# A change to a kernel

A Trainium2 kernel in raw Bass. Each change is traced through the code before it is run; then its result is given, and at the end why.

## The inputs

From the reference program:

~~~python
kernel_name = 'mk_metaformer_d4_conv_nchw256_r4_7619d2'
~~~

The reference program's inputs, by name, type and shape:

~~~text
x: float32 [16, 64, 24, 24]
L0_conv_w1: float32 [8, 64]
L0_conv_b1: float32 [8]
L0_conv_w2: float32 [64, 8]
L0_conv_b2: float32 [64]
L0_ffn_gate_w: float32 [64, 8]
L0_ffn_gate_b: float32 [8]
L0_ffn_W1: float32 [8, 64, 128]
L0_ffn_b1: float32 [8, 128]
L0_ffn_W2: float32 [8, 128, 64]
L0_ffn_b2: float32 [8, 64]
L1_conv_w1: float32 [8, 64]
L1_conv_b1: float32 [8]
L1_conv_w2: float32 [2, 128, 8]
L1_conv_b2: float32 [2, 128]
L1_ffn_Wr: float32 [64, 8]
L1_ffn_br: float32 [8]
L1_ffn_ln_g: float32 [8, 64]
L1_ffn_ln_b: float32 [8, 64]
L1_ffn_W1: float32 [8, 64, 256]
L1_ffn_b1: float32 [8, 256]
L1_ffn_W2: float32 [8, 256, 64]
L1_ffn_b2: float32 [8, 64]
L2_conv_w1: float32 [32, 64]
L2_conv_w2: float32 [64, 32]
L2_conv_w_enc: float32 [1, 64]
L2_conv_b_enc: float32 [1]
L2_ffn_router_w: float32 [8, 64]
L2_ffn_w1: float32 [8, 682, 64]
L2_ffn_w2: float32 [8, 64, 682]
L2_ffn_w3: float32 [8, 682, 64]
L3_conv_weight: float32 [64, 1, 3, 3]
L3_conv_bias: float32 [64]
L3_ffn_router_w: float32 [8, 64]
L3_ffn_w1: float32 [8, 682, 64]
L3_ffn_w2: float32 [8, 64, 682]
L3_ffn_w3: float32 [8, 682, 64]
~~~

## The kernel

This version passes the check below. Parts that the changes do not touch are left out, as marked.

~~~python
import numpy as np
import concourse.bass as bass
from concourse import mybir
from contextlib import ExitStack
FP32 = mybir.dt.float32
FP16 = mybir.dt.float16
I32 = mybir.dt.int32
ALU = mybir.AluOpType
ACT = mybir.ActivationFunctionType
AX = mybir.AxisListType
ds = bass.ds
B, C, HW = 16, 64, 24
PIX = HW * HW
P = 128
HALVES = 2
HB = B // HALVES
QS = HB // 2
NTOK = HB * PIX
NT = NTOK // P
QT = NT // 2
E, TOPK = 8, 2
ROWS = 256
SUB = ROWS // P
UNROLL = 4
JOIN = 1
TILES = -(-((TOPK * NTOK + E * (ROWS - 1)) // ROWS) // UNROLL) * UNROLL
WORD = 7
MAXE = -(-NTOK // ROWS)
AHEAD = 3
WSCALE = 16.0
RW = 2 * C + 2
H0, H1, H2 = 128, 256, 682
CH = 114
NCH = 6
HP = NCH * CH
SPLIT = 2
NSP, NFU = 2 * SPLIT, NCH - 2 * SPLIT
TBANK = 4
TB = [(b * TBANK, min(QT, (b + 1) * TBANK)) for b in range(-(-QT // TBANK))]
EPS_C, EPS_T = 1e-6, 1e-5
BIG = 1e30
_K = {}
_at = 0
for _n, _w in (("ident", P), ("tri", P), ("blk", P), ("i2", C), ("haar", QT * QS * 4), ("ind", QT * QS),
               ("mask", 2), ("e8", E), ("k4", 4), ("tile", TILES + WORD - UNROLL), ("thr", MAXE)):
    _K[_n] = (_at, _w)
    _at += _w
KCOLS = _at
def constants():
    k = np.zeros((P, KCOLS), np.float32)
    p = np.arange(P)
    def put(name, a):
        k[:, _K[name][0]:_K[name][0] + _K[name][1]] = np.asarray(a, np.float32).reshape(-1, _K[name][1])
# ... lines 54 to 63 left out
    put("haar", own[:, :, :, None] * sign[:, :, None, :])
    put("ind", own)
    put("mask", np.stack([p < P // 2, p >= P // 2], -1))
    put("e8", (E - np.arange(E))[None])
    put("k4", (4 - np.arange(4))[None])
    put("tile", np.arange(TILES + WORD - UNROLL)[None] - 1)
    put("thr", (np.arange(MAXE) * ROWS)[None])
    return k
_S = {}
# ... lines 73 to 78 left out
SCOLS = _at
def token_major(x):
    a = x.reshape(HALVES, 2, QS, C, PIX).transpose(0, 2, 4, 1, 3).reshape(HALVES, QT, P, 2 * C)
    return np.ascontiguousarray(a.transpose(0, 2, 1, 3).reshape(HALVES, P, NT * C))
def image_major(t):
    a = t.reshape(HALVES, P, QT, 2, C).transpose(0, 2, 1, 3, 4).reshape(HALVES, QS, PIX, 2, C)
    return np.ascontiguousarray(a.transpose(0, 3, 1, 4, 2).reshape(B, C, HW, HW))
def small_table(w):
    t = np.zeros((P, SCOLS), np.float32)
    def put(name, rows, cols, a):
        at = _S[name][0]
        t[rows, at + cols.start:at + cols.stop] = a
# ... lines 91 to 118 left out
def bias_table(w):
    ln = [np.concatenate([w[f"L1_ffn_ln_{n}"].T] * 2, 0) for n in ("g", "b")]
    b1 = [w["L0_ffn_b1"].T, w["L1_ffn_b1"].reshape(2 * E, P).T]
    b2 = [np.broadcast_to(w[f"L{l}_ffn_b2"].reshape(1, E * C), (P, E * C)) for l in (0, 1)]
    return np.ascontiguousarray(np.concatenate(b1 + ln + b2, 1))
def narrow_experts(w, l):
    up = np.concatenate([w[f"L{l}_ffn_W1"].transpose(1, 0, 2).reshape(C, -1)] * 2, 0)
    w2 = w[f"L{l}_ffn_W2"].reshape(E, -1, P, C).transpose(2, 0, 1, 3).reshape(P, -1)
    return np.ascontiguousarray(np.concatenate([up, w2], 1))
# ... lines 128 to 134 left out
    split = d[:NSP].transpose(1, 2, 0, 3).reshape(CH, E * NSP * C)
# ... lines 136 to 139 left out
    def __init__(self):
        self.n = {}
    def __call__(self, sem, by=1):
        self.n[id(sem)] = self.n.get(id(sem), 0) + by
        return self.n[id(sem)]
def program(nc, I, out):
    ctx = ExitStack()
    with ctx:
        def sb(name, shape, dt=FP32):
            return ctx.enter_context(nc.sbuf_tensor(name, shape, dt))
        def sem(name):
            return ctx.enter_context(nc.semaphore(name))
        rows_d = [nc.dram_tensor(f"rows_{h}", [TILES * ROWS, RW // 2], I32).ap() for h in range(HALVES)]
        y_d = [nc.dram_tensor(f"y_{h}", [TILES * ROWS, C], FP32).ap() for h in range(HALVES)]
        K = sb("K", [P, KCOLS])
        S = sb("S", [P, SCOLS])
        x = [sb(f"x{h}", [P, NT, C]) for h in range(HALVES)]
        xn = sb("xn", [P, NT, C])
        tmp = sb("tmp", [P, NT, C])
        rowsb = [sb(f"rowsb{h}", [P, NT, RW], FP16) for h in range(HALVES)]
# ... lines 160 to 185 left out
        NEID = TILES + WORD - UNROLL
# ... lines 187 to 189 left out
        eid = [sb(f"eid{h}", [1, TILES // UNROLL], I32) for h in range(HALVES)]
        pos = [sb(f"pos{h}", [P, TOPK, NT], I32) for h in range(HALVES)]
        gts = [sb(f"gts{h}", [P, TOPK, NT]) for h in range(HALVES)]
        mx = sb("mx", [P, 2, 4, C])
        srow = sb("srow", [1, 2, HB * C])
        nsW = sb("nsW", [P, QS, C])
        sm = sb("sm", [P, 64])
        mid = sb("mid", [P, QS])
        gate = sb("gate", [P, QS])
        par = sb("par", [P, 4, QS])
        gx = sb("gx", [P, 4 * QS * C])
        nsA, nsY, nsZ = (gx[:, k * QS * C:(k + 1) * QS * C].rearrange("p (s c) -> p s c", c=C) for k in (1, 2, 3))
        xs = [sb(f"xs{i}", [P, SUB * RW], FP16) for i in range(UNROLL)]
        xT = [sb(f"xT{i}", [P, ROWS], FP16) for i in range(UNROLL)]
        gt = [sb(f"gt{i}", [P, SUB]) for i in range(UNROLL)]
        act = [sb(f"act{i}", [P, 2 * ROWS]) for i in range(2)]
        hb = [sb(f"hb{i}", [P, 2 * ROWS]) for i in range(2)]
        prod = act + hb
        hl = [sb(f"hl{i}", [P, 4 * ROWS], FP16) for i in range(SPLIT)]
        hid = hb
        NARROW = {0: E * (H0 + C), 1: E * (H1 + 2 * C)}
        up_in = {0: stage[0][:, 0:E * H0], 1: stage[1][:, 0:E * H1]}
        w2_in = {0: stage[0][:, E * H0:NARROW[0]], 1: stage[1][:, E * H1:NARROW[1]]}
        hid_hl = [t[:, :] for t in hl] + [t[:, :].bitcast(FP16) for t in act]
        yb = [sb(f"yb{i}", [P, SUB * C]) for i in range(2)]
        ysb = [sb(f"ysb{i}", [P, SUB * C]) for i in range(UNROLL)]
        PW = HW + 2
        pad = w01[:, 0:2 * QS * PW * PW].bitcast(FP32).rearrange("p (s a b) -> p s a b", s=QS, a=PW)
        PB = [ctx.enter_context(nc.psum_tensor(f"bank{i}", [P, 512], FP32)) for i in range(8)]
        def kc(name, rows=P):
            return K[0:rows, _K[name][0]:_K[name][0] + _K[name][1]]
        def sc(name, p0=0, p1=P):
            return S[p0:p1, _S[name][0]:_S[name][0] + _S[name][1]]
        ident = kc("ident")
        PARTS = [(0, 4 * TBANK), (4 * TBANK, NT)]
        NP = len(PARTS)
        names = ("const_ld small_ld rows_zero x_ld0 x_ld1 dve_chain consts_done centred squared "
                 "var_ready std_ready xn_ready mixed_ready sums_ps rows_ready cov_ps diag_ready tr_ps normv_ready "
                 "norm_root ns_ready ns_ps col_ps v_ready hid_ps hid_ready gate_ps gate_ready gain_ps applied "
                 "pool_ps out4_ps out4_ready gate_wide par_ready band_ps band_ready z_ps z_ready t_ps t_done "
                 "split_hi logits_ps logit_shift exp_ready onehot_ready rank_ps pos_ready route_ready first_sent second_gate second_sent "
                 "first_added xT_ps xT_done h_ps s_ready hp_ready y_grp y_done "
                 "stage_ld0 stage_ld1 stage_used w_hi w_lo gelu_ready prod_ready hi_ready conv_done res_ps stored "
                 "bias_ld b_done l1b_ps w01_done table_zero").split()
        s = {n: sem(n) for n in names}
        xs_ld = [sem(f"xs_ld{i}") for i in range(UNROLL)]
        second_added = [sem(f"second_added{p}") for p in range(NP)]
        y_st = [sem(f"y_st{i}") for i in range(UNROLL)]
        block = ctx.enter_context(nc.Block())
        NL = 4
        PIECES, UPW = 5, E // 2 * HP
        NZERO = HALVES * -(-(TILES * ROWS // P * RW) // (NT * RW))
        G = [1, 1, 3, 3]
        order = [(l, h) for l in range(NL) for h in range(HALVES)]
        def n_of(l, h):
            return l * HALVES + h
        def group_base(l, h):
            return sum(G[a] * TILES for a, b in order[:n_of(l, h)])
        def tile_base(l, h):
            return n_of(l, h) * TILES
        LOOPS = TILES // UNROLL
        assert (LOOPS - 2) % JOIN == 0
        def experts(eng, h, i, tiles=range(-1, WORD - 1)):
            w = eng.value_load(eid[h][0:1, ds(i, 1)], min_val=0, max_val=E ** WORD - 1)
            return {k: eng.snap((w >> (3 * (k + 1))) & (E - 1), min_val=0, max_val=E - 1) for k in tiles}
        def middle(eng, body):
            with eng.Fori(0, (LOOPS - 2) // JOIN) as i:
                for j in range(JOIN):
                    body(i * JOIN + (j + 1))
        def split_base(l, h):
            return (n_of(l, h) - n_of(2, 0)) * TILES * SPLIT
        def hold(k, g):
            return prod[g if g < SPLIT else SPLIT + k % 2]
        def wait_from(eng, semaphore, value):
            if not isinstance(value, int) or value > 0:
                eng.wait_ge(semaphore, value)
        def pieces(q, s4):
            m = s4 // 2
            if s4 % 2 == 0:
                return [xn[:, 2 * (9 * m + t) + q, :] for t in range(4)] + [mx[:, 0, 2 * m + q, :]]
            return [mx[:, 1, 2 * m + q, :]] + [xn[:, 2 * (9 * m + 5 + t) + q, :] for t in range(4)]
        def pair(t, j):
            return t[:, 2 * j:2 * j + 2, :].rearrange("p q c -> p (q c)")
        def words(h):
            return rowsb[h][:, :, :].rearrange("p t c -> p (t c)").bitcast(I32)
        def gate_column(h):
            return words(h).bitcast(FP32).rearrange("p (t c) -> p t c", c=RW // 2)[:, :, RW // 2 - 1]
        def gain_view(v):
            m, k = divmod(v, 3)
            t0 = 9 * m + (0, 4, 5)[k]
            return t0, t0 + (4, 1, 4)[k]
        NV = 6
        GAIN_BANKS = [(6, 7), (0, 1), (2, 3), (4, 5)]
        @block.sync
        def _(sp):
# ... lines 285 to 292 left out
            def load_stage(l, pieces):
                for k in pieces:
                    if l == 2 and k < 2:
                        sp.wait_ge(s["stage_used"], k + 1)
                    else:
                        sp.wait_ge(s["w_lo"], (l - 2) * PIECES + max(k - 1, 0))
                    if k < 4:
                        dst, src = stage[k % 2][:, 0:UPW], I[f"up{l}"][:, k * UPW:(k + 1) * UPW]
                    else:
                        dst, src = stage[k % 2][0:CH, 0:E * NCH * C], I[f"down{l}"]
                    sp.dma_start(dst, src).then_inc(s[f"stage_ld{k % 2}"], 16)
            load_stage(2, range(2))
            def moe(l, h):
                n, tb = n_of(l, h), tile_base(l, h)
                ahead = AHEAD if l < 2 else 2
                def load(t, i, k):
                    r = (k + t) % UNROLL
                    wait_from(sp, s["xT_done"], i * UNROLL + (tb + k + t - UNROLL + 1))
                    sp.dma_start(xs[r][:, :].bitcast(I32), rows_d[h][ds((i * UNROLL + (k + t)) * ROWS, ROWS), :].rearrange(
                        "(p s) c -> p (s c)", s=SUB)).then_inc(xs_ld[r], 16)
                def store(i, k):
                    sp.wait_ge(s["y_done"], i * UNROLL + (tb + k + 1))
                    sp.dma_start(y_d[h][ds((i * UNROLL + k) * ROWS, ROWS), :].rearrange(
                        "(p s) c -> p (s c)", s=SUB), ysb[k][:, :]).then_inc(y_st[k], 16)
                sp.wait_ge(s["first_sent"], 16 * NT * (n + 1))
                sp.wait_ge(s["second_sent"], 16 * NT * (n + 1))
                for k in range(UNROLL):
                    load(0, 0, k)
                for k in range(ahead):
                    load(UNROLL, 0, k)
                def body(i, first=False, last=False):
                    for k in range(UNROLL):
                        if not (last and k + ahead >= UNROLL):
                            load(UNROLL + ahead, i, k)
                        if k > 0:
                            store(i, k - 1)
                        elif not first:
                            store(i - 1, UNROLL - 1)
                body(0, first=True)
                with sp.Fori(1, LOOPS - 2) as i:
                    body(i)
                body(LOOPS - 2, last=True)
                for k in range(UNROLL + 1):
                    store(*divmod((LOOPS - 1) * UNROLL - 1 + k, UNROLL))
            for l in range(NL):
                if l == 3:
                    load_stage(3, range(1, 5))
                for h in range(HALVES):
                    moe(l, h)
                if l == 0:
                    load_stage(2, range(2, 5))
                    load_stage(3, range(1))
            for h in range(HALVES):
                for p, (t0, t1) in enumerate(PARTS):
                    sp.wait_ge(second_added[p], 16 * (t1 - t0) * (n_of(NL - 1, h) + 1))
                    sp.dma_start(out[h].rearrange("p (t c) -> p t c", c=C)[:, t0:t1, :], x[h][:, t0:t1, :]
                                 ).then_inc(s["stored"], 16)
            sp.wait_ge(s["stored"], 16 * NP * HALVES)
        @block.gpsimd
        def _(pool):
            pool.memset(rowsb[0][:, :, :], 0.0).then_inc(s["rows_zero"], 1)
            pool.memset(onef[:, :], 1.0).then_inc(s["rows_zero"], 1)
            pool.wait_ge(s["rows_zero"], 2)
            for h in range(HALVES):
                pool.wait_ge(s[f"x_ld{h}"], 16)
            for h in range(HALVES):
                flat = rows_d[h].rearrange("(p r) c -> p (r c)", p=P)
                per = TILES * ROWS // P * (RW // 2)
                for a in range(0, per, NT * RW // 2):
                    w = min(NT * RW // 2, per - a)
                    pool.dma_start(flat[:, a:a + w], words(0)[:, 0:w]).then_inc(s["table_zero"], 16)
            pool.wait_ge(s["table_zero"], 16 * NZERO)
            def scatter(l, h):
                n = n_of(l, h)
                pool.wait_ge(s["pos_ready"], n + 1)
                for j in range(NT):
                    pool.indirect_dma_start(rows_d[h], bass.IndirectOffsetOnAxis(pos[h][:, 0, j:j + 1], 0),
                                            words(h)[:, j * RW // 2:(j + 1) * RW // 2], None).then_inc(s["first_sent"], 16)
                pool.wait_ge(s["first_sent"], 16 * NT * (n + 1))
                pool.tensor_copy(gate_column(h), gts[h][:, 1, :]).then_inc(s["second_gate"], 1)
                pool.wait_ge(s["second_gate"], n + 1)
                for j in range(NT):
                    pool.indirect_dma_start(rows_d[h], bass.IndirectOffsetOnAxis(pos[h][:, 1, j:j + 1], 0),
                                            words(h)[:, j * RW // 2:(j + 1) * RW // 2], None).then_inc(s["second_sent"], 16)
            def gather(l, h):
                n = n_of(l, h)
                for k in range(UNROLL):
                    pool.wait_ge(y_st[k], 16 * LOOPS * (n + 1))
                for j in range(NT):
                    pool.indirect_dma_start(x[h][:, j, :], None, y_d[h], bass.IndirectOffsetOnAxis(pos[h][:, 0, j:j + 1], 0),
                                            compute_op=ALU.add).then_inc(s["first_added"], 16)
                pool.wait_ge(s["first_added"], 16 * NT * (n + 1))
                for p, (t0, t1) in enumerate(PARTS):
                    for j in range(t0, t1):
                        pool.indirect_dma_start(x[h][:, j, :], None, y_d[h], bass.IndirectOffsetOnAxis(pos[h][:, 1, j:j + 1], 0),
                                                compute_op=ALU.add).then_inc(second_added[p], 16)
            for l in range(NL):
                for h in range(HALVES):
                    scatter(l, h)
                for h in range(HALVES):
                    gather(l, h)
        @block.scalar
        def _(a):
            turn = Turn()
            def ln():
                for t0, t1 in PARTS:
                    a.wait_ge(s["centred"], turn(s["centred"]))
                    a.activation(tmp[:, t0:t1, :], xn[:, t0:t1, :], ACT.Square).then_inc(s["squared"], 1)
                a.wait_ge(s["var_ready"], turn(s["var_ready"]))
                a.activation(st[:, 3, :], st[:, 2, :], ACT.Sqrt).then_inc(s["std_ready"], 1)
# ... lines 403 to 430 left out
            def prep(l, h):
                ln()
                if n_of(l, h) == 0:
                    a.wait_ge(s["small_ld"], 16)
                conv(l)
                ln()
                for p, (t0, t1) in enumerate(PARTS):
                    a.wait_ge(s["xn_ready"], 2 * NP * n_of(l, h) + NP + p + 1)
                    a.activation(rowsb[h][:, t0:t1, 0:C], xn[:, t0:t1, :], ACT.Copy).then_inc(s["split_hi"], 1)
                a.wait_ge(s["logit_shift"], turn(s["logit_shift"]))
                a.activation(ex[:, :], ex[:, :], ACT.Exp).then_inc(s["exp_ready"], 1)
            def wprep(l):
                if l == 3:
                    a.wait_ge(s["y_done"], tile_base(3, 0))
                for k in range(PIECES):
                    a.wait_ge(s[f"stage_ld{k % 2}"], 16 * turn(s[f"stage_ld{k % 2}"]))
                    if k < 4:
                        dst = (gA, uA)[k // 2][:, k % 2 * UPW:(k % 2 + 1) * UPW]
                        src = stage[k % 2][:, 0:UPW]
                    else:
                        dst = dV[:, :, 0, :]
                        src = stage[0][0:CH, 0:E * NSP * C].rearrange("p (k c) -> p k c", c=C)
                    a.activation(dst, src, ACT.Copy, scale=WSCALE).then_inc(s["w_hi"], 1)
# ... lines 454 to 456 left out
                def body(i):
                    es = experts(a, h, i, range(UNROLL))
                    for k in range(UNROLL):
                        v = i * UNROLL + (gb + k)
                        a.wait_ge(s["h_ps"], v + 1)
                        wait_from(a, s["hp_ready"], v - 1)
                        wait_from(a, s["y_grp"], v - 3)
                        for c in range(chunks):
                            o = slice(c * ROWS, (c + 1) * ROWS)
                            b1 = b1T[l][:, ds(es[k] * chunks + c, 1)]
                            for dst in (hid[k % 2], hid_hl[k]):
                                ins = a.activation(dst[:, o], PB[k][:, o], ACT.Gelu, scale=1.0 / WSCALE, bias=b1)
                        ins.then_inc(s["gelu_ready"], 1)
# ... lines 470 to 472 left out
            def moe23(l, h):
# ... lines 474 to 485 left out
                def high(i, k, g):
                    w = i * (UNROLL * G[l]) + (gb + k * G[l] + g)
                    a.wait_ge(s["prod_ready"], w + 1 - g0)
                    a.wait_ge(s["y_grp"], w + 1 - G[l])
                    a.activation(hl[g][0:CH, 0:2 * ROWS], hold(k, g)[0:CH, :], ACT.Copy).then_inc(s["hi_ready"], 1)
                def take(i, k, t):
                    r = (k + t) % UNROLL
                    a.wait_ge(s["xT_ps"], i * UNROLL + (tb + k + t + 1))
                    a.wait_ge(s["y_done"], i * UNROLL + (tb + k + t - UNROLL + 1))
                    gv = xs[r][:, :].bitcast(FP32).rearrange("p (s c) -> p s c", s=SUB)[:, :, RW // 2 - 1]
                    a.activation(gt[r][:, :], gv, ACT.Copy, scale=1.0 / WSCALE ** 2)
                    a.activation(xT[r][:, :], PB[6 + r % 2][:, :].bitcast(FP16)[:, 0:ROWS], ACT.Copy
                                 ).then_inc(s["xT_done"], 1)
                def body(i, last=False):
                    for k in range(UNROLL):
                        for g in range(G[l]):
                            silu(i, k, g)
                            if g > 0:
                                high(i, k, g - 1)
                            if g == 1 and not (last and k + 2 >= UNROLL):
                                take(i, k, 2)
# ... lines 507 to 533 left out
        def _(v):
            turn = Turn()
            def link(ins):
                ins.then_inc(s["dve_chain"], 1)
                v.wait_ge(s["dve_chain"], turn(s["dve_chain"]))
            def bc(ap, m):
                return ap.unsqueeze(2).broadcast_to([ap.shape[0], ap.shape[1], m])
            def bt(ap, m):
                return ap.unsqueeze(1).broadcast_to([ap.shape[0], m, ap.shape[1]])
            def ln(xh, eps, added=None):
                for p, (t0, t1) in enumerate(PARTS):
                    if isinstance(added, str):
                        v.wait_ge(s[added], 16)
                    elif added is not None:
                        v.wait_ge(second_added[p], 16 * (t1 - t0) * (added + 1))
                    link(v.tensor_reduce(st[:, 0, t0:t1], xh[:, t0:t1, :], AX.X, ALU.add))
                    link(v.tensor_scalar(st[:, 1, t0:t1], st[:, 0, t0:t1], 1.0 / C, None, ALU.mult))
                    v.tensor_tensor(xn[:, t0:t1, :], xh[:, t0:t1, :], bc(st[:, 1, t0:t1], C), ALU.subtract
                                    ).then_inc(s["centred"], 1)
                for t0, t1 in PARTS:
                    v.wait_ge(s["squared"], turn(s["squared"]))
                    ins = v.tensor_reduce(st[:, 0, t0:t1], tmp[:, t0:t1, :], AX.X, ALU.add)
                link(ins)
                v.tensor_scalar(st[:, 2, :], st[:, 0, :], 1.0 / C, eps, ALU.mult, ALU.add).then_inc(s["var_ready"], 1)
                v.wait_ge(s["std_ready"], turn(s["std_ready"]))
                link(v.reciprocal(st[:, 4, :], st[:, 3, :]))
                link(v.tensor_tensor(st[:, 5, :], st[:, 4, :], st[:, 4, :], ALU.mult))
                link(v.tensor_tensor(st[:, 5, :], st[:, 5, :], st[:, 2, :], ALU.mult))
                link(v.tensor_scalar(st[:, 5, :], st[:, 5, :], -0.5, 1.5, ALU.mult, ALU.add))
                link(v.tensor_tensor(st[:, 4, :], st[:, 4, :], st[:, 5, :], ALU.mult))
                for t0, t1 in PARTS:
                    v.tensor_tensor(xn[:, t0:t1, :], xn[:, t0:t1, :], bc(st[:, 4, t0:t1], C), ALU.mult
                                    ).then_inc(s["xn_ready"], 1)
                v.wait_ge(s["xn_ready"], turn(s["xn_ready"], NP))
# ... lines 568 to 644 left out
                def sk(c):
                    return sm[:, c:c + 16].rearrange("p (s k) -> p s k", k=4)
                link(v.tensor_reduce(sm[:, 32:36], sk(16), AX.X, ALU.max))
                link(v.tensor_tensor(sk(36), sk(16), bc(sm[:, 32:36], 4), ALU.is_equal))
                link(v.tensor_tensor(sk(36), sk(36), bt(kc("k4"), QS), ALU.mult))
# ... lines 650 to 658 left out
            def t_count(k):
                t_seen[0] += k
                return t_seen[0]
            def tr_out(dst_flat):
                for b, (j0, j1) in enumerate(TB):
                    v.wait_ge(s["t_ps"], turn(s["t_ps"]))
                    v.tensor_copy(dst_flat[:, j0 * P:j1 * P], PB[b][:, 0:(j1 - j0) * P]).then_inc(s["t_done"], 1)
# ... lines 666 to 693 left out
            def top(src, mask, m):
                link(v.tensor_tensor(eq[:, :, :], src, bc(m, E), ALU.is_equal))
                link(v.tensor_tensor(eq[:, :, :], eq[:, :, :], bt(kc("e8"), NT), ALU.mult))
                link(v.tensor_reduce(st[:, 7, :], eq[:, :, :], AX.X, ALU.max))
                link(v.tensor_tensor(mask[:, :, :], eq[:, :, :], bc(st[:, 7, :], E), ALU.is_equal))
            def route(l, h):
# ... lines 700 to 717 left out
                v.tensor_tensor(ex[:, NT * E:], m2, m1, ALU.subtract).then_inc(s["logit_shift"], 1)
# ... lines 719 to 728 left out
                        link(v.tensor_scalar(st[:, 2, :], st[:, 2, :], 1e-9, None, ALU.add))
                    link(v.reciprocal(st[:, 3, :], st[:, 2, :]))
                    link(v.tensor_tensor(gts[h][:, :, :], gts[h][:, :, :], bt(st[:, 3, :], TOPK), ALU.mult))
                link(v.tensor_copy(gate_column(h), gts[h][:, 0, :]))
                v.wait_ge(s["rank_ps"], turn(s["rank_ps"]))
                rank = PB[6][:, 0:E * NT].rearrange("p (e t) -> p e t", e=E)
                cnt = PB[7][:, 0:E * NT].rearrange("p (e t) -> p e t", e=E)
# ... lines 736 to 742 left out
                link(v.tensor_tensor(cv, bc(r8[:, 0, :], MAXE), bt(kc("thr"), E), ALU.is_gt))
# ... lines 744 to 764 left out
                for k in reversed(range(WORD - 1)):
                    link(v.scalar_tensor_tensor(eidw, eidw, float(E), eidr[:, k:k + TILES - UNROLL + 1:UNROLL], ALU.mult, ALU.add))
                v.tensor_copy(eid[h][:, :], eidw).then_inc(s["route_ready"], 1)
            def prep(l, h):
                ln(x[h], EPS_C, n_of(l - 1, h) if l > 0 else f"x_ld{h}")
                (conv0, conv1, conv2, conv3)[l](x[h], h)
                if n_of(l, h) == 0:
                    v.wait_ge(s["table_zero"], 16 * NZERO)
                ln(x[h], EPS_T)
                route(l, h)
            def wprep():
                for k in range(PIECES):
                    v.wait_ge(s["w_hi"], turn(s["w_hi"]))
                    if k < 4:
                        hi, lo = ((gA, gB), (uA, uB))[k // 2]
                        at = slice(k % 2 * UPW, (k % 2 + 1) * UPW)
                        v.scalar_tensor_tensor(lo[:, at], stage[k % 2][:, 0:UPW], WSCALE, hi[:, at], ALU.mult, ALU.subtract
                                               ).then_inc(s["w_lo"], 1)
                    else:
                        src = stage[0][0:CH, 0:E * NSP * C].rearrange("p (k c) -> p k c", c=C)
                        v.scalar_tensor_tensor(dV[:, :, 1, :], src, WSCALE, dV[:, :, 0, :], ALU.mult, ALU.subtract)
                        v.tensor_scalar(dF[:, :], stage[0][0:CH, E * NSP * C:E * NCH * C], WSCALE, None, ALU.mult
                                        ).then_inc(s["w_lo"], 1)
            def moe(l, h):
                n, tb, gb = n_of(l, h), tile_base(l, h), group_base(l, h)
                def evict(i, k, e=None):
                    t = i * UNROLL + (tb + k)
                    v.wait_ge(s["y_grp"], i * (UNROLL * G[l]) + (gb + (k + 1) * G[l]))
                    wait_from(v, y_st[k], i * 16 + 16 * LOOPS * n)
                    wait_from(v, s["y_done"], t - 1)
                    y = yb[k % 2][:, :].rearrange("p (u c) -> p u c", u=SUB)
                    if l < 2:
                        src = PB[4 + k % 2][:, 0:SUB * C].rearrange("p (u c) -> p u c", u=SUB)
                        ins = v.tensor_tensor(y, src, bt(b2R[l][:, ds(e * C, C)], SUB), ALU.add)
                    else:
                        src = PB[4 + k % 2][:, 0:SUB * 2 * C].rearrange("p (u s c) -> p u c s", u=SUB, s=2)
                        ins = v.tensor_reduce(y, src, AX.X, ALU.add)
                    ins.then_inc(s["b_done"], 1)
                    v.wait_ge(s["b_done"], t + 2)
                    v.tensor_tensor(ysb[k][:, :].rearrange("p (u c) -> p u c", u=SUB), y, bc(gt[k][:, :], C), ALU.mult
                                    ).then_inc(s["y_done"], 1)
                def take(i, k, t):
                    r = (k + t) % UNROLL
                    v.wait_ge(s["xT_ps"], i * UNROLL + (tb + k + t + 1))
                    gv = xs[r][:, :].bitcast(FP32).rearrange("p (s c) -> p s c", s=SUB)[:, :, RW // 2 - 1]
                    if t == UNROLL - 1:
                        wait_from(v, s["y_done"], i * UNROLL + (tb + k))
                    v.tensor_scalar(gt[r][:, :], gv, 1.0 / WSCALE, None, ALU.mult)
                    v.tensor_copy(xT[r][:, :], PB[6 + r % 2][:, :].bitcast(FP16)[:, 0:ROWS]).then_inc(s["xT_done"], 1)
                def split(i, k):
                    v.wait_ge(s["gelu_ready"], i * UNROLL + (gb + k + 1))
                    w = (l + 1) * ROWS
                    p = hid_hl[k]
                    v.tensor_tensor(p[:, 2 * ROWS:2 * ROWS + w], hid[k % 2][:, 0:w], p[:, 0:w], ALU.subtract
                                    ).then_inc(s["hp_ready"], 1)
# ... lines 820 to 832 left out
                def product(i, k, g):
                    q = k * G[l] + g
                    p = hold(k, g)[0:CH, :]
                    v.wait_ge(s["s_ready"], i * (UNROLL * G[l]) + (gb + q + 1 - g0))
                    v.tensor_tensor(p, PB[2 + q % 2][0:CH, :], p, ALU.mult).then_inc(s["prod_ready"], 1)
                def low(i, k, g):
                    v.wait_ge(s["hi_ready"], i * (UNROLL * SPLIT) + (sb_ + k * SPLIT + g + 1))
                    v.tensor_tensor(hl[g][0:CH, 2 * ROWS:4 * ROWS], hold(k, g)[0:CH, :], hl[g][0:CH, 0:2 * ROWS], ALU.subtract
                                    ).then_inc(s["hp_ready"], 1)
# ... lines 842 to 894 left out
                    moe(l, h)
                if l == 0:
                    wprep()
        @block.tensor
        def _(pe):
            turn = Turn()
            def wait_part(n, norm, j):
                for p, (t0, _) in enumerate(PARTS):
                    if 2 * j == t0:
                        pe.wait_ge(s["xn_ready"], NP * (2 * n + norm) + p + 1)
            def transposes(src, sem_ps, n=None, norm=0):
                for b, (j0, j1) in enumerate(TB):
# ... lines 907 to 956 left out
            def hidden(c, hr):
                pe.wait_ge(s["v_ready"], turn(s["v_ready"]))
                pe.matmul(PB[4][0:hr, 0:QS], sc(f"{c}w1"), sm[:, 20:24], start=True, stop=True).then_inc(s["hid_ps"], 1)
                pe.wait_ge(s["hid_ready"], turn(s["hid_ready"]))
# ... lines 961 to 972 left out
            def gate_tail(c, hr):
                hidden(c, hr)
                pe.matmul(PB[5][:, 0:QS], sc(f"{c}w2", 0, hr), mid[0:hr, :], start=True, stop=True).then_inc(s["gate_ps"], 1)
                pe.wait_ge(s["gate_wide"], turn(s["gate_wide"]))
                spread(gate, 0)
            def sums(n, cols, w):
                for j in range(QT):
                    wait_part(n, 0, j)
                    ins = pe.matmul(PB[0][:, 0:w], pair(xn, j), kc(cols)[:, j * w:(j + 1) * w], start=(j == 0), stop=(j == QT - 1))
                return ins
# ... lines 983 to 992 left out
            def conv2(n):
                sums(n, "haar", QS * 4).then_inc(s["band_ps"], 1)
                pe.wait_ge(s["band_ready"], turn(s["band_ready"]))
                pe.matmul(PB[1][:, 0:16], wencb[:, :], sm[:, 0:16], start=True, stop=True).then_inc(s["z_ps"], 1)
                gate_tail("c2", C)
# ... lines 998 to 1003 left out
            def route(l, h):
                pe.wait_ge(s["applied"], n_of(l, h) + 1)
                transposes(lambda j: pair(xn, j), s["t_ps"], n_of(l, h), 1)
                flat = tmp[:, :, :].rearrange("p t c -> p (t c)")
                for b, (j0, j1) in enumerate(TB):
                    pe.wait_ge(s["t_done"], turn(s["t_done"]))
                    for j in range(j0, j1):
                        ins = pe.matmul(PB[5][:, j * 16:(j + 1) * 16], flat[:, j * P:(j + 1) * P], sc(f"r{l}"),
                                        start=True, stop=True)
                ins.then_inc(s["logits_ps"], 1)
                pe.wait_ge(s["onehot_ready"], turn(s["onehot_ready"]))
                pe.matmul(PB[6][:, 0:E * NT], tri16[:, :], mt[:, :], start=True, stop=True)
                pe.matmul(PB[7][:, 0:E * NT], one16[:, :], mt[:, :], start=True, stop=True).then_inc(s["rank_ps"], 1)
            def prep(l, h):
                n = n_of(l, h)
                if n > 0:
                    pe.wait_ge(s["route_ready"], n)
                if l == 0:
                    pe.wait_ge(s["xn_ready"], NP * (2 * n + 1))
                (conv0, conv1, conv2, conv3)[l](n)
                route(l, h)
# ... lines 1025 to 1155 left out
def kernel(**inputs):
# ... lines 1157 to 1166 left out
    for name, arr in arrays.items():
        aps[name] = nc.dram_tensor(name, arr.shape, mybir.dt.from_np(arr.dtype), kind="ExternalInput").ap()
    out = nc.dram_tensor("out", (HALVES, P, NT * C), FP32, kind="ExternalOutput").ap()
# ... lines 1170 to 1173 left out
~~~

## The check

Each version is built for the chip and then run in the instruction-level simulator with its race detector on. The run must end, and the outputs must be finite and agree with the reference within bounds. A version can fail by a data race, a semaphore race, a deadlock, NaN or inf, wrong values, a read of memory that it has not written, or a refusal by the build. The simulator fills memory that was never written with NaN and refuses most reads of bytes that still belong to an earlier tile. The race detector takes semaphore waits and drains, with what follows from them, as order. Queue order serves between TensorE's matmuls and transposes, except in the row-tile case below; on another engine it does not order a compute instruction's write after an earlier compute instruction's read, whatever the distance. It also counts as data races, when nothing orders them, two engines on one PSUM bank and 32-partition quadrant, reads included; two matmuls from different row tiles of one tiling mode into one bank and quadrant; and two Pool instructions in which different Q7 cores both read or both write the same 16 partitions, the cores being counted from each operand's start partition. A wait on an engine's compute instruction covers its earlier compute instructions. Most reads of SBUF or PSUM bytes last written under another tensor's name are refused, padding included.

## Change 1, to the kernel above

~~~diff
--- before.py
+++ after.py
@@ -39,10 +39,11 @@
 TB = [(b * TBANK, min(QT, (b + 1) * TBANK)) for b in range(-(-QT // TBANK))]
 EPS_C, EPS_T = 1e-6, 1e-5
 BIG = 1e30
+FAR = 33632256.0
 _K = {}
 _at = 0
 for _n, _w in (("ident", P), ("tri", P), ("blk", P), ("i2", C), ("haar", QT * QS * 4), ("ind", QT * QS),
-               ("mask", 2), ("e8", E), ("k4", 4), ("tile", TILES + WORD - UNROLL), ("thr", MAXE)):
+               ("mask", 2), ("e8", E), ("k4", 4), ("dest", TOPK * NT), ("tile", TILES + WORD - UNROLL), ("thr", MAXE)):
     _K[_n] = (_at, _w)
     _at += _w
 KCOLS = _at
@@ -64,6 +65,8 @@
     put("haar", own[:, :, :, None] * sign[:, :, None, :])
     put("ind", own)
     put("mask", np.stack([p < P // 2, p >= P // 2], -1))
+    dest = p[:, None] * NT + np.arange(NT)[None]
+    put("dest", np.concatenate([dest + k * NTOK for k in range(TOPK)], 1))
     put("e8", (E - np.arange(E))[None])
     put("k4", (4 - np.arange(4))[None])
     put("tile", np.arange(TILES + WORD - UNROLL)[None] - 1)
@@ -149,8 +152,9 @@
             return ctx.enter_context(nc.sbuf_tensor(name, shape, dt))
         def sem(name):
             return ctx.enter_context(nc.semaphore(name))
-        rows_d = [nc.dram_tensor(f"rows_{h}", [TILES * ROWS, RW // 2], I32).ap() for h in range(HALVES)]
-        y_d = [nc.dram_tensor(f"y_{h}", [TILES * ROWS, C], FP32).ap() for h in range(HALVES)]
+        NL = 4
+        rows_d = [[nc.dram_tensor(f"rows_{l}_{h}", [TILES * ROWS, RW // 2], I32).ap() for h in range(HALVES)] for l in range(NL)]
+        y_d = [nc.dram_tensor(f"y_{h}", [TOPK * NTOK, C], FP32).ap() for h in range(HALVES)]
         K = sb("K", [P, KCOLS])
         S = sb("S", [P, SCOLS])
         x = [sb(f"x{h}", [P, NT, C]) for h in range(HALVES)]
@@ -190,18 +194,19 @@
         eid = [sb(f"eid{h}", [1, TILES // UNROLL], I32) for h in range(HALVES)]
         pos = [sb(f"pos{h}", [P, TOPK, NT], I32) for h in range(HALVES)]
         gts = [sb(f"gts{h}", [P, TOPK, NT]) for h in range(HALVES)]
-        mx = sb("mx", [P, 2, 4, C])
-        srow = sb("srow", [1, 2, HB * C])
+        mx = tmp[:, 0:8, :].rearrange("p (k t) c -> p k t c", k=2)
         nsW = sb("nsW", [P, QS, C])
         sm = sb("sm", [P, 64])
         mid = sb("mid", [P, QS])
         gate = sb("gate", [P, QS])
         par = sb("par", [P, 4, QS])
         gx = sb("gx", [P, 4 * QS * C])
+        srow = gx[0:1, :].rearrange("p (k c) -> p k c", k=2)
         nsA, nsY, nsZ = (gx[:, k * QS * C:(k + 1) * QS * C].rearrange("p (s c) -> p s c", c=C) for k in (1, 2, 3))
         xs = [sb(f"xs{i}", [P, SUB * RW], FP16) for i in range(UNROLL)]
         xT = [sb(f"xT{i}", [P, ROWS], FP16) for i in range(UNROLL)]
-        gt = [sb(f"gt{i}", [P, SUB]) for i in range(UNROLL)]
+        ids = [sb(f"ids{h}", [P, TILES * SUB], I32) for h in range(HALVES)]
+        land = sb("land", [P, NT, C])
         act = [sb(f"act{i}", [P, 2 * ROWS]) for i in range(2)]
         hb = [sb(f"hb{i}", [P, 2 * ROWS]) for i in range(2)]
         prod = act + hb
@@ -211,7 +216,6 @@
         up_in = {0: stage[0][:, 0:E * H0], 1: stage[1][:, 0:E * H1]}
         w2_in = {0: stage[0][:, E * H0:NARROW[0]], 1: stage[1][:, E * H1:NARROW[1]]}
         hid_hl = [t[:, :] for t in hl] + [t[:, :].bitcast(FP16) for t in act]
-        yb = [sb(f"yb{i}", [P, SUB * C]) for i in range(2)]
         ysb = [sb(f"ysb{i}", [P, SUB * C]) for i in range(UNROLL)]
         PW = HW + 2
         pad = w01[:, 0:2 * QS * PW * PW].bitcast(FP32).rearrange("p (s a b) -> p s a b", s=QS, a=PW)
@@ -227,18 +231,21 @@
                  "var_ready std_ready xn_ready mixed_ready sums_ps rows_ready cov_ps diag_ready tr_ps normv_ready "
                  "norm_root ns_ready ns_ps col_ps v_ready hid_ps hid_ready gate_ps gate_ready gain_ps applied "
                  "pool_ps out4_ps out4_ready gate_wide par_ready band_ps band_ready z_ps z_ready t_ps t_done "
-                 "split_hi logits_ps logit_shift exp_ready onehot_ready rank_ps pos_ready route_ready first_sent second_gate second_sent "
-                 "first_added xT_ps xT_done h_ps s_ready hp_ready y_grp y_done "
+                 "split_hi logits_ps logit_shift exp_ready onehot_ready rank_ps pos_ready route_ready second_dest second_sent "
+                 "xT_ps xT_done h_ps s_ready hp_ready y_grp y_done combined "
                  "stage_ld0 stage_ld1 stage_used w_hi w_lo gelu_ready prod_ready hi_ready conv_done res_ps stored "
-                 "bias_ld b_done l1b_ps w01_done table_zero").split()
+                 "bias_ld b_done l1b_ps w01_done").split()
         s = {n: sem(n) for n in names}
         xs_ld = [sem(f"xs_ld{i}") for i in range(UNROLL)]
-        second_added = [sem(f"second_added{p}") for p in range(NP)]
+        first_sent = [sem(f"first_sent{p}") for p in range(NP)]
+        table_filled = [[sem(f"table_filled_{l}_{h}") for h in range(HALVES)] for l in range(NL)]
+        y_in = [[sem(f"y_in_{h}_{p}") for p in range(NP)] for h in range(HALVES)]
         y_st = [sem(f"y_st{i}") for i in range(UNROLL)]
         block = ctx.enter_context(nc.Block())
-        NL = 4
         PIECES, UPW = 5, E // 2 * HP
-        NZERO = HALVES * -(-(TILES * ROWS // P * RW) // (NT * RW))
+        FILL = TILES * ROWS // P * (RW // 2)
+        BLANK = NT * C // (RW // 2)
+        NFILL = -(-FILL // (BLANK * (RW // 2)))
         G = [1, 1, 3, 3]
         order = [(l, h) for l in range(NL) for h in range(HALVES)]
         def n_of(l, h):
@@ -272,7 +279,10 @@
             return t[:, 2 * j:2 * j + 2, :].rearrange("p q c -> p (q c)")
         def words(h):
             return rowsb[h][:, :, :].rearrange("p t c -> p (t c)").bitcast(I32)
-        def gate_column(h):
+        def returned(l, h):
+            free = xn if (l, h) == (NL - 1, 1) else land
+            return [words(h).bitcast(FP32)[:, 0:NT * C].rearrange("p (t c) -> p t c", c=C), free[:, :, :]]
+        def dest_column(h):
             return words(h).bitcast(FP32).rearrange("p (t c) -> p t c", c=RW // 2)[:, :, RW // 2 - 1]
         def gain_view(v):
             m, k = divmod(v, 3)
@@ -308,32 +318,34 @@
                 def load(t, i, k):
                     r = (k + t) % UNROLL
                     wait_from(sp, s["xT_done"], i * UNROLL + (tb + k + t - UNROLL + 1))
-                    sp.dma_start(xs[r][:, :].bitcast(I32), rows_d[h][ds((i * UNROLL + (k + t)) * ROWS, ROWS), :].rearrange(
+                    sp.dma_start(xs[r][:, :].bitcast(I32), rows_d[l][h][ds((i * UNROLL + (k + t)) * ROWS, ROWS), :].rearrange(
                         "(p s) c -> p (s c)", s=SUB)).then_inc(xs_ld[r], 16)
-                def store(i, k):
-                    sp.wait_ge(s["y_done"], i * UNROLL + (tb + k + 1))
-                    sp.dma_start(y_d[h][ds((i * UNROLL + k) * ROWS, ROWS), :].rearrange(
-                        "(p s) c -> p (s c)", s=SUB), ysb[k][:, :]).then_inc(y_st[k], 16)
-                sp.wait_ge(s["first_sent"], 16 * NT * (n + 1))
+                sp.wait_ge(first_sent[0], 16 * PARTS[0][1] * (n + 1))
+                sp.wait_ge(first_sent[1], 16 * (NT - PARTS[0][1]) * (n + 1))
                 sp.wait_ge(s["second_sent"], 16 * NT * (n + 1))
                 for k in range(UNROLL):
                     load(0, 0, k)
                 for k in range(ahead):
                     load(UNROLL, 0, k)
-                def body(i, first=False, last=False):
+                if h > 0:
+                    bring(l, 0)
+                def body(i, last=False):
                     for k in range(UNROLL):
                         if not (last and k + ahead >= UNROLL):
                             load(UNROLL + ahead, i, k)
-                        if k > 0:
-                            store(i, k - 1)
-                        elif not first:
-                            store(i - 1, UNROLL - 1)
-                body(0, first=True)
+                body(0)
                 with sp.Fori(1, LOOPS - 2) as i:
                     body(i)
                 body(LOOPS - 2, last=True)
-                for k in range(UNROLL + 1):
-                    store(*divmod((LOOPS - 1) * UNROLL - 1 + k, UNROLL))
+            def bring(l, h):
+                for k in range(UNROLL):
+                    sp.wait_ge(y_st[k], 16 * SUB * LOOPS * (n_of(l, h) + 1))
+                if (l, h) != (NL - 1, 1):
+                    wait_from(sp, s["combined"], NP * n_of(l, h))
+                for p, (t0, t1) in enumerate(PARTS):
+                    for k in range(TOPK):
+                        src = y_d[h][k * NTOK:(k + 1) * NTOK, :].rearrange("(p t) c -> p t c", p=P)[:, t0:t1, :]
+                        sp.dma_start(returned(l, h)[k][:, t0:t1, :], src).then_inc(y_in[h][p], 16)
             for l in range(NL):
                 if l == 3:
                     load_stage(3, range(1, 5))
@@ -342,55 +354,65 @@
                 if l == 0:
                     load_stage(2, range(2, 5))
                     load_stage(3, range(1))
+                bring(l, 1)
             for h in range(HALVES):
                 for p, (t0, t1) in enumerate(PARTS):
-                    sp.wait_ge(second_added[p], 16 * (t1 - t0) * (n_of(NL - 1, h) + 1))
+                    sp.wait_ge(s["combined"], NP * ((NL - 1) * HALVES + h) + p + 1)
                     sp.dma_start(out[h].rearrange("p (t c) -> p t c", c=C)[:, t0:t1, :], x[h][:, t0:t1, :]
                                  ).then_inc(s["stored"], 16)
             sp.wait_ge(s["stored"], 16 * NP * HALVES)
         @block.gpsimd
         def _(pool):
-            pool.memset(rowsb[0][:, :, :], 0.0).then_inc(s["rows_zero"], 1)
+            blank = land[:, :, :].rearrange("p t c -> p (t c)")[:, 0:BLANK * (RW // 2)]
+            pool.memset(blank, 0.0).then_inc(s["rows_zero"], 1)
             pool.memset(onef[:, :], 1.0).then_inc(s["rows_zero"], 1)
             pool.wait_ge(s["rows_zero"], 2)
+            pool.memset(blank.rearrange("p (r c) -> p r c", c=RW // 2)[:, :, RW // 2 - 1], FAR).then_inc(s["rows_zero"], 1)
+            pool.wait_ge(s["rows_zero"], 3)
             for h in range(HALVES):
                 pool.wait_ge(s[f"x_ld{h}"], 16)
-            for h in range(HALVES):
-                flat = rows_d[h].rearrange("(p r) c -> p (r c)", p=P)
-                per = TILES * ROWS // P * (RW // 2)
-                for a in range(0, per, NT * RW // 2):
-                    w = min(NT * RW // 2, per - a)
-                    pool.dma_start(flat[:, a:a + w], words(0)[:, 0:w]).then_inc(s["table_zero"], 16)
-            pool.wait_ge(s["table_zero"], 16 * NZERO)
+            for l in range(NL):
+                for h in range(HALVES):
+                    flat = rows_d[l][h].rearrange("(p r) c -> p (r c)", p=P)
+                    for c0 in range(0, FILL, BLANK * (RW // 2)):
+                        w = min(BLANK * (RW // 2), FILL - c0)
+                        pool.dma_start(flat[:, c0:c0 + w], blank.bitcast(I32)[:, 0:w]
+                                       ).then_inc(table_filled[l][h], 16)
             def scatter(l, h):
                 n = n_of(l, h)
+                pool.wait_ge(table_filled[l][h], 16 * NFILL)
                 pool.wait_ge(s["pos_ready"], n + 1)
-                for j in range(NT):
-                    pool.indirect_dma_start(rows_d[h], bass.IndirectOffsetOnAxis(pos[h][:, 0, j:j + 1], 0),
-                                            words(h)[:, j * RW // 2:(j + 1) * RW // 2], None).then_inc(s["first_sent"], 16)
-                pool.wait_ge(s["first_sent"], 16 * NT * (n + 1))
-                pool.tensor_copy(gate_column(h), gts[h][:, 1, :]).then_inc(s["second_gate"], 1)
-                pool.wait_ge(s["second_gate"], n + 1)
-                for j in range(NT):
-                    pool.indirect_dma_start(rows_d[h], bass.IndirectOffsetOnAxis(pos[h][:, 1, j:j + 1], 0),
-                                            words(h)[:, j * RW // 2:(j + 1) * RW // 2], None).then_inc(s["second_sent"], 16)
-            def gather(l, h):
-                n = n_of(l, h)
-                for k in range(UNROLL):
-                    pool.wait_ge(y_st[k], 16 * LOOPS * (n + 1))
-                for j in range(NT):
-                    pool.indirect_dma_start(x[h][:, j, :], None, y_d[h], bass.IndirectOffsetOnAxis(pos[h][:, 0, j:j + 1], 0),
-                                            compute_op=ALU.add).then_inc(s["first_added"], 16)
-                pool.wait_ge(s["first_added"], 16 * NT * (n + 1))
+                def send(k, j, sent):
+                    pool.indirect_dma_start(rows_d[l][h], bass.IndirectOffsetOnAxis(pos[h][:, k, j:j + 1], 0),
+                                            words(h)[:, j * RW // 2:(j + 1) * RW // 2], None).then_inc(sent, 16)
                 for p, (t0, t1) in enumerate(PARTS):
                     for j in range(t0, t1):
-                        pool.indirect_dma_start(x[h][:, j, :], None, y_d[h], bass.IndirectOffsetOnAxis(pos[h][:, 1, j:j + 1], 0),
-                                                compute_op=ALU.add).then_inc(second_added[p], 16)
+                        send(0, j, first_sent[p])
+                        yield
+                for p, (t0, t1) in enumerate(PARTS):
+                    pool.wait_ge(first_sent[p], 16 * (t1 - t0) * (n + 1))
+                    pool.tensor_copy(dest_column(h)[:, t0:t1], kc("dest")[:, NT + t0:NT + t1]).then_inc(s["second_dest"], 1)
+                    pool.wait_ge(s["second_dest"], NP * n + p + 1)
+                    for j in range(t0, t1):
+                        send(1, j, s["second_sent"])
+                        yield
+            def back(l, h, aside):
+                n, todo = n_of(l, h), TOPK * NT
+                for t in range(TILES):
+                    for _ in range((t + 1) * todo // TILES - t * todo // TILES):
+                        next(aside, None)
+                    pool.wait_ge(s["y_done"], tile_base(l, h) + t + 1)
+                    for u in range(SUB):
+                        pool.indirect_dma_start(y_d[h], bass.IndirectOffsetOnAxis(ids[h][:, t * SUB + u:t * SUB + u + 1], 0),
+                                                ysb[t % UNROLL][:, u * C:(u + 1) * C], None, bounds_check=TOPK * NTOK - 1,
+                                                oob_is_err=False).then_inc(y_st[t % UNROLL], 16)
+                for _ in aside:
+                    pass
             for l in range(NL):
-                for h in range(HALVES):
-                    scatter(l, h)
-                for h in range(HALVES):
-                    gather(l, h)
+                for _ in scatter(l, 0):
+                    pass
+                back(l, 0, scatter(l, 1))
+                back(l, 1, iter(()))
         @block.scalar
         def _(a):
             turn = Turn()
@@ -491,9 +513,8 @@
                 def take(i, k, t):
                     r = (k + t) % UNROLL
                     a.wait_ge(s["xT_ps"], i * UNROLL + (tb + k + t + 1))
-                    a.wait_ge(s["y_done"], i * UNROLL + (tb + k + t - UNROLL + 1))
-                    gv = xs[r][:, :].bitcast(FP32).rearrange("p (s c) -> p s c", s=SUB)[:, :, RW // 2 - 1]
-                    a.activation(gt[r][:, :], gv, ACT.Copy, scale=1.0 / WSCALE ** 2)
+                    dest = xs[r][:, :].bitcast(FP32).rearrange("p (s c) -> p s c", s=SUB)[:, :, RW // 2 - 1]
+                    a.activation(ids[h][:, ds((i * UNROLL + (k + t)) * SUB, SUB)], dest, ACT.Copy)
                     a.activation(xT[r][:, :], PB[6 + r % 2][:, :].bitcast(FP16)[:, 0:ROWS], ACT.Copy
                                  ).then_inc(s["xT_done"], 1)
                 def body(i, last=False):
@@ -540,12 +561,23 @@
                 return ap.unsqueeze(2).broadcast_to([ap.shape[0], ap.shape[1], m])
             def bt(ap, m):
                 return ap.unsqueeze(1).broadcast_to([ap.shape[0], m, ap.shape[1]])
+            def combine(l, h, p):
+                t0, t1 = PARTS[p]
+                v.wait_ge(y_in[h][p], 16 * TOPK * (l + 1))
+                back = [r[:, t0:t1, :] for r in returned(l, h)]
+                for k in range(TOPK):
+                    ins = v.scalar_tensor_tensor(back[k], back[k], 1.0 / WSCALE ** (1 if l < 2 else 2), bc(gts[h][:, k, t0:t1], C),
+                                                 ALU.mult, ALU.mult)
+                link(ins)
+                link(v.tensor_tensor(x[h][:, t0:t1, :], x[h][:, t0:t1, :], back[0], ALU.add))
+                v.tensor_tensor(x[h][:, t0:t1, :], x[h][:, t0:t1, :], back[1], ALU.add).then_inc(s["combined"], 1)
+                v.wait_ge(s["combined"], turn(s["combined"]))
             def ln(xh, eps, added=None):
                 for p, (t0, t1) in enumerate(PARTS):
                     if isinstance(added, str):
                         v.wait_ge(s[added], 16)
                     elif added is not None:
-                        v.wait_ge(second_added[p], 16 * (t1 - t0) * (added + 1))
+                        combine(*divmod(added, HALVES), p)
                     link(v.tensor_reduce(st[:, 0, t0:t1], xh[:, t0:t1, :], AX.X, ALU.add))
                     link(v.tensor_scalar(st[:, 1, t0:t1], st[:, 0, t0:t1], 1.0 / C, None, ALU.mult))
                     v.tensor_tensor(xn[:, t0:t1, :], xh[:, t0:t1, :], bc(st[:, 1, t0:t1], C), ALU.subtract
@@ -729,7 +761,7 @@
                         link(v.tensor_scalar(st[:, 2, :], st[:, 2, :], 1e-9, None, ALU.add))
                     link(v.reciprocal(st[:, 3, :], st[:, 2, :]))
                     link(v.tensor_tensor(gts[h][:, :, :], gts[h][:, :, :], bt(st[:, 3, :], TOPK), ALU.mult))
-                link(v.tensor_copy(gate_column(h), gts[h][:, 0, :]))
+                link(v.tensor_copy(dest_column(h), kc("dest")[:, 0:NT]))
                 v.wait_ge(s["rank_ps"], turn(s["rank_ps"]))
                 rank = PB[6][:, 0:E * NT].rearrange("p (e t) -> p e t", e=E)
                 cnt = PB[7][:, 0:E * NT].rearrange("p (e t) -> p e t", e=E)
@@ -768,8 +800,6 @@
             def prep(l, h):
                 ln(x[h], EPS_C, n_of(l - 1, h) if l > 0 else f"x_ld{h}")
                 (conv0, conv1, conv2, conv3)[l](x[h], h)
-                if n_of(l, h) == 0:
-                    v.wait_ge(s["table_zero"], 16 * NZERO)
                 ln(x[h], EPS_T)
                 route(l, h)
             def wprep():
@@ -790,26 +820,20 @@
                 def evict(i, k, e=None):
                     t = i * UNROLL + (tb + k)
                     v.wait_ge(s["y_grp"], i * (UNROLL * G[l]) + (gb + (k + 1) * G[l]))
-                    wait_from(v, y_st[k], i * 16 + 16 * LOOPS * n)
-                    wait_from(v, s["y_done"], t - 1)
-                    y = yb[k % 2][:, :].rearrange("p (u c) -> p u c", u=SUB)
+                    wait_from(v, y_st[k], i * (16 * SUB) + 16 * SUB * LOOPS * n)
+                    y = ysb[k][:, :].rearrange("p (u c) -> p u c", u=SUB)
                     if l < 2:
                         src = PB[4 + k % 2][:, 0:SUB * C].rearrange("p (u c) -> p u c", u=SUB)
                         ins = v.tensor_tensor(y, src, bt(b2R[l][:, ds(e * C, C)], SUB), ALU.add)
                     else:
                         src = PB[4 + k % 2][:, 0:SUB * 2 * C].rearrange("p (u s c) -> p u c s", u=SUB, s=2)
                         ins = v.tensor_reduce(y, src, AX.X, ALU.add)
-                    ins.then_inc(s["b_done"], 1)
-                    v.wait_ge(s["b_done"], t + 2)
-                    v.tensor_tensor(ysb[k][:, :].rearrange("p (u c) -> p u c", u=SUB), y, bc(gt[k][:, :], C), ALU.mult
-                                    ).then_inc(s["y_done"], 1)
+                    ins.then_inc(s["y_done"], 1)
                 def take(i, k, t):
                     r = (k + t) % UNROLL
                     v.wait_ge(s["xT_ps"], i * UNROLL + (tb + k + t + 1))
-                    gv = xs[r][:, :].bitcast(FP32).rearrange("p (s c) -> p s c", s=SUB)[:, :, RW // 2 - 1]
-                    if t == UNROLL - 1:
-                        wait_from(v, s["y_done"], i * UNROLL + (tb + k))
-                    v.tensor_scalar(gt[r][:, :], gv, 1.0 / WSCALE, None, ALU.mult)
+                    dest = xs[r][:, :].bitcast(FP32).rearrange("p (s c) -> p s c", s=SUB)[:, :, RW // 2 - 1]
+                    v.tensor_copy(ids[h][:, ds((i * UNROLL + (k + t)) * SUB, SUB)], dest)
                     v.tensor_copy(xT[r][:, :], PB[6 + r % 2][:, :].bitcast(FP16)[:, 0:ROWS]).then_inc(s["xT_done"], 1)
                 def split(i, k):
                     v.wait_ge(s["gelu_ready"], i * UNROLL + (gb + k + 1))
@@ -895,6 +919,9 @@
                     moe(l, h)
                 if l == 0:
                     wprep()
+            for h in range(HALVES):
+                for p in range(NP):
+                    combine(NL - 1, h, p)
         @block.tensor
         def _(pe):
             turn = Turn()
~~~

### Trace

**Step 1. Diff by hunk.**
- `FAR`, plus a `dest` constant of 72 columns.
- `rows_d` becomes one table per (l, h); `y_d` becomes `[9216, C]`, indexed by destination.
- `mx` becomes a view of `tmp`, and `srow` a view of `gx`. `gt` and `yb` go; `ids` and `land` come.
- Semaphores: `table_filled[l][h]`, `y_in[h][p]`, `first_sent[p]`, `combined`, `second_dest`. `table_zero` goes.
- SP: the stores go, and `bring` loads `y_d` into `rowsb[h]` and `land` (or `xn`).
- Pool: fills eight tables from `land`, scatters through a generator, and writes `ysb` out in `back`.
- ACT and DVE `take` write `ids`; DVE gains `combine`; `evict` writes `ysb` directly.

**Step 2. Sizes.** NTOK = 4608, NT = 36 and RW//2 = 65. TILES: 11256//256 = 43, rounded up to 44, so LOOPS = 11. FILL = 88·65 = 5720. BLANK = 2304//65 = 35, so one piece is 2275 words. The pieces are 2275, 2275 and 1170, which makes NFILL = 3. Each piece starts on a multiple of 65, so the FAR column stays aligned. `wait_ge(table_filled[l][h], 16 * NFILL)` is 48, which is what three DMAs give.

**Step 3. Is FAR harmless?** 33632256 = 2^25 + 77824, with fp32 bits 0x4C004C00; both fp16 halves are 16.0. As an index it exceeds 9215, so `oob_is_err=False` drops the row. Valid destinations stay below 9216 and are exact in fp32.

**Step 4. Do the destination index and the view agree?** `dest` is p·36 + t + k·4608. `bring` reads `y_d[h][k * NTOK:...]` as `"(p t) c -> p t c"`, the same mapping. Every real (token, k) pair has one row, so every element of `y_d` that is read has been written.

**Step 5. Can scatter overwrite its destination column early?** The first pass sends part p into `first_sent[p]`. Pool then waits for 16·(t1−t0)·(n+1), copies `dest_column`, waits on `second_dest` at 2n+p+1, and sends. The operands are in SBUF, which is legal for Pool. `K` is ordered through `pos_ready`, since DVE reads constants before producing it. This closes.

**Step 6. Can half 1's `second_sent` satisfy half 0's wait?** In `back(l,0)`, tile t brings the number of generator steps taken to (t+1)·72//44. The first second-pass send is step 37, reached at t = 22. By then Pool has waited for `y_done` of tile 21, which needs SP's loads, and those come after SP's wait on `second_sent`. No mixing is possible.

**Step 7. `ysb` and `y_st`.** Each tile issues two DMAs, 32 increments. `evict` at trip i waits for i·32 + 352·n. Trip 0 of n = 0 needs none, trip 5 waits for 160 and trip 10 for 320. `bring` waits for 16·2·11·(n+1) = 352(n+1). The counts are right. The removed `b_done` and `y_done` waits protected `yb` and `gt`, which no longer exist.

**Step 8. `ids`.** For DVE `take`, the write precedes that tile's `y_done` on the same engine, and a wait on it covers earlier instructions. For ACT `take`, `xT_done` follows on ACT and feeds the matmul chain to `y_done`. Columns differ within a half. The next layer's rewrite comes after `combine`, which follows `bring` and its `y_st` waits. `xs` reuse waits for `xT_done`, after the `ids` read of `xs`. Ordered.

**Step 9. `bring` against its previous user.** For n ≥ 1, `wait_from(sp, s["combined"], NP * n_of(l, h))` makes all earlier combines finish before `land` is rewritten. (3,1) uses `xn` instead, so the last pair needs no such wait. `rowsb[h]` is free because SP waited for both send counts. `gts[h]` is read in `combine` before the next `route` rewrites it.

**Step 10. Who else uses `land` before n = 0?** Pool sets `blank = land[...]` and issues 24 DMAs in the order (0,0), (0,1), (1,0) … (3,1), each reading `land` and incrementing only its own `table_filled[l][h]`. The only waits on those semaphores are in `scatter(l,h)`. The first writer after the fills is `bring(0, 0)`, called by SP in `moe(0,1)`. It is `sp.dma_start(returned(l, h)[k][:, t0:t1, :], src)`, with `returned(0,0)[1]` = `land`.

Its waits are `y_st[k]` ≥ 352 and `combined` ≥ 0, which `wait_from` omits. Before it, SP waited for `first_sent` and `second_sent` with n = 1. Those reach back to `scatter(0,0)` and `scatter(0,1)`, hence to `table_filled[0][0]` and `[0][1]`. The 18 fills of layers 1 to 3 are awaited only by later scatters; `scatter(1,0)` comes after `back(0,1)`.

**Step 11. Does anything else order those 18 reads before the write?** The candidate is queue position: the layer-0 scatters were issued from Pool after all the fills, and their completions are awaited. The Trainium skill's DMA page states that completion is not FIFO per issuing engine, and that the ordering a kernel author has is the DMA's completion semaphore. It grants a narrower fact, that within one queue of one SDMA engine a completed later descriptor implies an earlier one has finished reading. On silicon that may protect the data where both DMAs cover the same engines. The detector counts semaphore waits and drains. "Covers its earlier ones" is given for an engine's instructions, and a Pool instruction that issues a fill is not that fill's completion. The removed `pool.wait_ge(s["table_zero"], 16 * NZERO)` and DVE's matching wait closed exactly this kind of overlap for `rowsb[0]`; nothing takes their place for `land`. The read and the write stay unordered by semaphores.

**Step 12. Remaining places.** `mx` takes `tmp[:, 0:8, :]`, the right shape, and `srow` takes gx's 1024 words; their uses in the convolutions are partly left out. The vector program's order of `prep`, `moe` and the layer-3 `wprep` is left out too. SP now runs `bring(2,1)`, which waits for `combined` ≥ 10, before `load_stage(3, range(1, 5))`. That would hang only if DVE's layer-3 `wprep` stood before `prep(3,0)`, and no printed line shows that. SBUF growth is about 3 KB, with no total available.

**Step 13. Weighing.** Indices, counts and most reuse chains hold. The finding is the fills of layers 1 to 3 reading `land` while SP's first `bring` writes it, with no awaited completion between them. It is absent on every schedule, since no wait names those semaphores in time. The doubt is whether same-queue DMA order is credited. The hidden `wprep` order is a smaller risk. The forecast is a data race on `land`.

Verdict before the run: it fails with a data race (chance of passing: 36 in 100).

### Result

The version passed the check. It also gave the right result on a Trainium2 chip.

## Why change 1 passed

A near version failed with a data race:

~~~text
RaceCondition: Single-core race (core 0)
WRITE(land) without proper synchronization with prior op READ(land) which is DVE instruction #1232, but this WRITE is only synchronized with DVE instructions through #1228. The current op is SDMA packets on HWDGE queue of SP (qSPDynamicHW) engines 0,1,2,3,4,5,6,7,8,9,10,11,12,13,14,15 (#202 on engine 0).
Prior Instruction I-10096 : DVE TensorTensor wait:S[dve_chain]>=306 out=[dt.float32@x0_set:[[2304, 128], [1, 1024]]] in=[dt.float32@x0_set:[[2304, 128], [1, 1024]], dt.float32@land_set:[[2304, 128], [1, 1024]]] op=AluOpType.add  update:S[combined]++1
[cut]
~~~

From that version to this one (the hunks that bear on the fault; 3 others are left out):

~~~diff
--- before.py
+++ after.py
@@ -279,6 +280,7 @@
         def words(h):
             return rowsb[h][:, :, :].rearrange("p t c -> p (t c)").bitcast(I32)
-        def returned(h):
-            return [words(h).bitcast(FP32)[:, 0:NT * C].rearrange("p (t c) -> p t c", c=C), land[:, :, :]]
+        def returned(l, h):
+            free = xn if (l, h) == (NL - 1, 1) else land
+            return [words(h).bitcast(FP32)[:, 0:NT * C].rearrange("p (t c) -> p t c", c=C), free[:, :, :]]
         def dest_column(h):
             return words(h).bitcast(FP32).rearrange("p (t c) -> p t c", c=RW // 2)[:, :, RW // 2 - 1]
@@ -339,8 +341,10 @@
                 for k in range(UNROLL):
                     sp.wait_ge(y_st[k], 16 * SUB * LOOPS * (n_of(l, h) + 1))
+                if (l, h) != (NL - 1, 1):
+                    wait_from(sp, s["combined"], NP * n_of(l, h))
                 for p, (t0, t1) in enumerate(PARTS):
                     for k in range(TOPK):
                         src = y_d[h][k * NTOK:(k + 1) * NTOK, :].rearrange("(p t) c -> p t c", p=P)[:, t0:t1, :]
-                        sp.dma_start(returned(h)[k][:, t0:t1, :], src).then_inc(y_in[h][p], 16)
+                        sp.dma_start(returned(l, h)[k][:, t0:t1, :], src).then_inc(y_in[h][p], 16)
             for l in range(NL):
                 if l == 3:
@@ -348,8 +352,8 @@
                 for h in range(HALVES):
                     moe(l, h)
-                bring(l, 1)
                 if l == 0:
                     load_stage(2, range(2, 5))
                     load_stage(3, range(1))
+                bring(l, 1)
             for h in range(HALVES):
                 for p, (t0, t1) in enumerate(PARTS):
@@ -558,5 +565,5 @@
                 t0, t1 = PARTS[p]
                 v.wait_ge(y_in[h][p], 16 * TOPK * (l + 1))
-                back = [r[:, t0:t1, :] for r in returned(h)]
+                back = [r[:, t0:t1, :] for r in returned(l, h)]
                 for k in range(TOPK):
                     ins = v.scalar_tensor_tensor(back[k], back[k], 1.0 / WSCALE ** (1 if l < 2 else 2), bc(gts[h][:, k, t0:t1], C),
~~~

The easiest place to break is `land`, one buffer that takes the second contribution for both halves. SP's `bring(l, 1)` refills it while DVE's `combine(l, 0, p)` may still be reading it. `y_st` does not cover this: it proves that expert output reached `y_d`, hence that the `y_done` instructions ran, not that a later combine ran.

The deciding rule is the check's own: only waits, and what follows from them, order the pair. For `bring(l, 1)`, `wait_from(sp, s["combined"], NP * n_of(l, h))` asks for 4l+2, which is both parts of half 0's combine. The last pair skips the wait and loads into `xn`, chosen in `returned`.

The near version had neither. Its message names the reader: I-10096, the add into `x0` from `land` that increments `combined`, 1024 elements wide, so part 0 (16×64). The write was ordered only through #1228, and the read is #1232. `combine` issues four instructions, so #1228 is likely the last expert `y_done`. The writer is an SP DMA, and in the printed code only `bring` writes `land` from SP. The read belongs to half 0's combine, and the next refill after that data is `bring(l, 1)`; the message does not give the layer.

Loading the stages before `bring(0, 1)` keeps the new wait from holding up weights that `wprep` needs; the old order with the wait was not run.

The trace in hindsight. Step 11 went wrong. It called the fills of layers 1 to 3 unordered against SP's first write of `land` because no wait names their `table_filled`. Yet it quoted the fact that closes this: within one queue of one SDMA engine, a completed later descriptor implies that earlier ones have finished reading.

The fills only read `land`. Later DMAs on the same Pool queue, the scatters and the `ysb` stores, are awaited through `first_sent`, `second_sent` and `y_st` before `bring(0, 0)`. Fills and `ysb` stores both span 128 partitions, so both use all 16 engines. The step assumed that the checker gives no credit for this; the pass fits its giving credit. The DMA page's warnings concern earlier writes, which may still be unfinished, and a later DMA that runs on fewer engines than the earlier one; neither reaches this pair.

The removed `table_zero` waits did not show the opposite: there ScalarE and DVE write `rowsb[0]` before the first scatter, so no later Pool DMA had been awaited.

Step 9 quoted the right wait and the `xn` choice, but ranked them below this false finding.

To carry over. When a buffer that DMAs read is overwritten later, check whether a later DMA on the same queue and the same engines has been awaited, since that proves the earlier reads done. When two halves share one landing buffer, look for a wait on the consumer's own semaphore.
